# A change to a kernel

A Trainium2 kernel in raw Bass. Each change is traced through the code before it is run; then its result is given, and at the end why.

## The inputs

From the reference program:

~~~python
kernel_name = 'mk_sandwich_d1_jaxref_r2_701821'
_drawn_inputs = setup_inputs
def setup_inputs(seed: int=0):
    np.random.seed(seed)
    _w = jnp.asarray
    def _L0_attn_setup():
        import jax, jax.numpy as jnp
        import numpy as np
        B, S, H, NH = (8, 2048, 512, 16)
        HD = H // NH
        EPS_ATTN = 1e-06
        EPS_LN = 1e-12
        key = jax.random.key(seed)
        ks = jax.random.split(key, 10)
        s = 1.0 / np.sqrt(H)
        return {'input_tensor': jax.random.normal(ks[0], (B, S, H), dtype=jnp.float32), 'attention_mask': jnp.zeros((B, S), dtype=jnp.int32), 'Wq': jax.random.normal(ks[1], (H, H), dtype=jnp.float32) * s, 'bq': jnp.zeros((H,), dtype=jnp.float32), 'Wk': jax.random.normal(ks[2], (H, H), dtype=jnp.float32) * s, 'bk': jnp.zeros((H,), dtype=jnp.float32), 'Wv': jax.random.normal(ks[3], (H, H), dtype=jnp.float32) * s, 'bv': jnp.zeros((H,), dtype=jnp.float32), 'Wd': jax.random.normal(ks[4], (H, H), dtype=jnp.float32) * s, 'bd': jnp.zeros((H,), dtype=jnp.float32), 'gamma': jnp.ones((H,), dtype=jnp.float32), 'beta': jnp.zeros((H,), dtype=jnp.float32)}
    _L0_attn_in = _L0_attn_setup()
    def _L0_ffn_setup():
        import jax, jax.numpy as jnp
        import numpy as np
        B, N, D = (4, 1024, 512)
        SPARSITY = 0.01
        key = jax.random.key(seed)
        k1, k2, k3 = jax.random.split(key, 3)
        x = jax.random.normal(k1, (B, N, D), dtype=jnp.float32)
        spatial = jax.random.normal(k2, (D, D), dtype=jnp.float32) * 0.02
        freq = jnp.fft.fft(spatial, axis=-1)
        k = int(D * SPARSITY)
        mag = jnp.abs(freq)
        kth = jax.lax.top_k(mag, k)[0][:, -1:]
        w_sparse = jnp.where(mag >= kth, freq, 0.0 + 0j)
        bias = jax.random.normal(k3, (D,), dtype=jnp.float32) * 0.01
        return {'x': x, 'w_freq_real': jnp.real(w_sparse).astype(jnp.float32), 'w_freq_imag': jnp.imag(w_sparse).astype(jnp.float32), 'bias': bias}
    _L0_ffn_in = _L0_ffn_setup()
    _d = {'L0_attn_input_tensor': _L0_attn_in['input_tensor'], 'L0_attn_attention_mask': _L0_attn_in['attention_mask'], 'L0_attn_Wq': _L0_attn_in['Wq'], 'L0_attn_bq': _L0_attn_in['bq'], 'L0_attn_Wk': _L0_attn_in['Wk'], 'L0_attn_bk': _L0_attn_in['bk'], 'L0_attn_Wv': _L0_attn_in['Wv'], 'L0_attn_bv': _L0_attn_in['bv'], 'L0_attn_Wd': _L0_attn_in['Wd'], 'L0_attn_bd': _L0_attn_in['bd'], 'L0_attn_gamma': _L0_attn_in['gamma'], 'L0_attn_beta': _L0_attn_in['beta'], 'L0_ffn_w_freq_real': _L0_ffn_in['w_freq_real'], 'L0_ffn_w_freq_imag': _L0_ffn_in['w_freq_imag'], 'L0_ffn_bias': _L0_ffn_in['bias']}
    _x0 = _d['L0_attn_input_tensor']
    _d['L0_attn_input_tensor'] = jax.random.normal(jax.random.fold_in(jax.random.key(seed), 1), (8, 2048, 512), dtype=_x0.dtype)
    del _x0
    return _d
def setup_inputs(seed=0):
    import zlib
    import numpy as np
    out = dict(_drawn_inputs(seed))
    spreads = {'L0_attn_bq': (0.0, 2.0),
     'L0_attn_bk': (0.0, 2.0),
     'L0_attn_bv': (0.0, 0.1),
     'L0_attn_bd': (0.0, 0.1),
     'L0_attn_gamma': (1.0, 0.2),
     'L0_attn_beta': (0.0, 0.1)}
    factors = {'L0_attn_Wq': 8.0, 'L0_attn_Wk': 8.0, 'L0_attn_Wv': 4.908, 'L0_ffn_bias': 21.837}
    for name, (base, spread) in spreads.items():
        noise = np.random.default_rng([zlib.crc32(name.encode()), seed]).standard_normal(out[name].shape)
        drawn = base * np.exp(spread * noise) if base else spread * noise
        out[name] = jnp.asarray(drawn.astype(out[name].dtype))
    for name, factor in factors.items():
        out[name] = (out[name] * factor).astype(out[name].dtype)
    return out
~~~

## The kernel

This version passes the check below. Parts that the changes do not touch are left out, as marked.

~~~python
from contextlib import ExitStack
import concourse.bass as bass
from concourse import mybir
P = 128
TPG = 4
F32 = mybir.dt.float32
F32R = mybir.dt.float32r
I32 = mybir.dt.int32
U32 = mybir.dt.uint32
ALU = mybir.AluOpType
ACT = mybir.ActivationFunctionType
EPS_LN = 1e-5
EPS_INNER = 1e-12
EPS_ATTN = 1e-6
RSQRT_MAGIC = 1597463007
NEWTON = 3
def ticks(i, c):
    return c * 4 + (i - 3)
def two_back(i, c):
    return c * 4 - 4 if i < 2 else c * 4 + (i - 5)
def steps(b, i, c):
    return c * 4 + (i - 3) + b * 2
def back(i, c, n):
    return (i - n, c) if i >= n else (i - n + TPG, c - 1)
def wait(eng, sem, count):
    if isinstance(count, int) and count <= 0:
        return
    eng.wait_ge(sem, count + 1)
# ... lines 29 to 31 left out
def build(nc, x, wq, wk, wv, wd, bq, bk, bv, bd, gamma, beta, wr, wi, fbias, dft, consts, spread_f, out):
    ROWS, D = x.shape
    C = D // P
    B = 8
    NG = ROWS // (B * P * TPG)
    NH = 16
    GR = TPG * P
    assert C == 4 and NG == 4 and D == 512 and GR == 512
    with ExitStack() as ctx:
        def sb(name, shape, dt=F32):
            return ctx.enter_context(nc.sbuf_tensor(name, shape, dt))
        def sem(name):
            return ctx.enter_context(nc.semaphore(name))
# ... lines 45 to 62 left out
        ksum_h = sb("ksum_h", [P, C, NH])
# ... lines 64 to 71 left out
        own_head = cst[:, 3 * P:].rearrange("p (u h) -> p u h", h=NH)
# ... lines 73 to 107 left out
        banks = [ctx.enter_context(nc.psum_tensor(f"bank{i}", [P, D], F32)) for i in range(8)]
# ... lines 109 to 114 left out
        t_ps = banks[6:8]
# ... lines 116 to 130 left out
        xthi, rq_ok, eq_ok, rk_ok, ek_ok, khi_ok, x1hi_ok, kx_act, kvwhi, den_ok, zhi_ok, qhi_ok = by_act[:12]
# ... lines 132 to 134 left out
        ln1_ok, xtlo, q_ok, k1_ok, k_ok, klo_ok, ksum_ok, kx_dve, kv_ok, kvwlo, z_ok, zlo_ok, qp_ok, r1g_ok, h_ok = by_dve[:15]
        bn_ok, mv_ok, (rs_ok, nm_ok, rsy_ok, x3lo, fin_ok), x2_ok = by_dve[15:18], by_dve[18:21], by_dve[21:26], by_dve[26:]
        by_pe = made_by("q_ps kx_done ksum_ps kv_ps kvw_ps d_ps dt_ps zt_ps zb_done hs_done x3t_ps y_ps") + sems("x1t_ps") + sems("k_ps")
        q_ps, kx_done, ksum_ps, kv_ps, kvw_ps, d_ps, dt_ps, zt_ps, zb_done, hs_done, x3t_ps, y_ps = by_pe[:12]
        x1t_ps, k_ps = by_pe[12:16], by_pe[16:]
        def start(eng, made):
            for one in made:
                eng.sem_inc(one, 1)
# ... lines 143 to 145 left out
        def _(sp):
            start(sp, by_sp)
            def load_xa(i, c, first_row):
                wait(sp, x1f_ok[i], c - 1)
                sp.dma_start(xa[:, i, :], x[bass.ds(first_row + i * P, P), :]).then_inc(xa_in[i], 16)
            def load_xb(i, c, first_row):
                wait(sp, x2_ok[i], c - 1)
                sp.dma_start(xb[:, i, :], x[bass.ds(first_row + i * P, P), :]).then_inc(xb_in[i], 16)
            def store(i, c, first_row):
                wait(sp, fin_ok, ticks(i, c))
                sp.dma_start(out[bass.ds(first_row + i * P, P), :], x2[:, i, :]).then_inc(out_st[i], 16)
            for dst, src in ((wr_sb, chunked(wr)), (wi_sb, chunked(wi)), (cosm, chunked(dft[0])),
                             (sinm, chunked(dft[1])), (ncos, chunked(dft[2])), (cst[:], consts)):
                sp.dma_start(dst, src).then_inc(w_in, 16)
            for i in range(TPG):
                load_xa(i, 1, 0)
            for dst, src in ((gamma_bc[:], gamma), (beta_bc[:], beta), (bk1_bc[:], bk), (bv_bc[:], bv)):
                sp.dma_start(dst, src.partition_broadcast(P)).then_inc(w_in2, 16)
            sp.dma_start(bq_col[:], bq).then_inc(w_in2, 16)
            sp.dma_start(den_sb, spread_f).then_inc(w_in2, 16)
            sp.dma_start(w_vT[:], chunked(wv)).then_inc(w_in2, 16)
            sp.dma_start(w_dT[:], chunked(wd)).then_inc(w_in2, 16)
            sp.dma_start(x1f[:], chunked(wq)).then_inc(w_in3, 16)
            sp.wait_ge(split_done, 1)
            sp.dma_start(x1f[:], chunked(wk)).then_inc(w_in3, 16)
            sp.wait_ge(split_done, 2)
            sp.dma_start(x1f[:, 0, :], fbias.partition_broadcast(P)).then_inc(w_in3, 16)
            sp.dma_start(x1f[:, 1, :], bd.partition_broadcast(P)).then_inc(w_in3, 16)
            sp.wait_ge(setup_done, 1)
            for i in range(TPG):
                load_xa(i, 2, GR)
            def batch(b, last):
                row = b * (NG * GR)
                for i in range(TPG):
                    load_xb(i, b * NG + 1, row)
                for g in range(2, NG + 2):
                    wrapped = last and g >= NG
                    for i in range(TPG):
                        load_xa(i, b * NG + (g + 1), 0 if wrapped else row + g * GR)
                for k in range(NG * TPG + TPG):
                    g, i = divmod(k, TPG)
                    if k >= TPG:
                        store(i, b * NG + g, row + (g - 1) * GR)
                    if g + 1 < NG:
                        load_xb(i, b * NG + (g + 2), row + (g + 1) * GR)
            with sp.Fori(0, B - 1) as b:
                batch(b, False)
            batch(B - 1, True)
            for i in range(TPG):
                wait(sp, out_st[i], 16 * B * NG)
        @block.gpsimd
        def _(pool):
            start(pool, by_pool)
            pool.memset(eps_col[:, 0:1], EPS_LN).then_inc(pre, 1)
            pool.memset(eps_col[:, 1:2], EPS_INNER).then_inc(pre, 1)
            pool.memset(eps_col[:, 2:3], 1.0).then_inc(pre, 1)
            def x1lo(i, c):
                wait(pool, x1hi_ok, ticks(i, c))
                pool.tensor_tensor(x1_lo[i], x1f[:, i, :], x1_hi[i], ALU.subtract).then_inc(x1lo_ok[i], 1)
            def kacc(i, c, b):
                wait(pool, k_ok, ticks(i, c))
                wait(pool, kacc_zero, b + 1)
                if i:
                    wait(pool, kacc_ok, ticks(i - 1, c))
                else:
                    wait(pool, kacc_ok, c * 4 - 4)
                pool.tensor_tensor(k_acc[:], k_acc[:], k_f[:, i % 2, :], ALU.add).then_inc(kacc_ok, 1)
            def affine(i, c):
                wait(pool, n_ok, ticks(i, c))
                pool.tensor_tensor(h[:, i % 2, :], h[:, i % 2, :], gamma_bc[:], ALU.mult).then_inc(gam_ok, 1)
                wait(pool, gam_ok, ticks(i, c))
                pool.tensor_tensor(h[:, i % 2, :], h[:, i % 2, :], beta_bc[:], ALU.add).then_inc(gb_ok, 1)
            def q_low(i, c, g):
                wait(pool, qhi_ok, ticks(i, c))
                s = slice(i * P, (i + 1) * P)
                pool.tensor_tensor(act_T[:, 1, :, s], q_T[:, :, bass.ds(g * GR + i * P, P)], act_T[:, 0, :, s],
                                   ALU.subtract).then_inc(qlo_ok, 1)
            pool.wait_ge(pre, 3)
            pool.wait_ge(setup_done, 1)
            with pool.Fori(0, B) as b:
                wait(pool, kv_ps, b)
                pool.tensor_tensor(cols[:], eps_col[:, 0:2], eps_col[:, 0:2], ALU.add)
                pool.memset(k_acc[:], 0.0).then_inc(kacc_zero, 1)
                with pool.Fori(0, NG) as g:
                    c = pool.snap(b * NG + g + 1)
                    for i in range(TPG):
                        x1lo(i, c)
                    for i in range(TPG):
                        kacc(i, c, b)
                c0 = pool.snap(b * NG + 1)
                q_low(0, c0, 0)
                with pool.Fori(0, NG - 1) as g:
                    c = pool.snap(b * NG + g + 1)
                    for i in range(3):
                        q_low(i + 1, c, g)
                        affine(i, c)
                    q_low(0, c + 1, g + 1)
                    affine(3, c)
                c3 = pool.snap(b * NG + NG)
                for i in range(3):
                    q_low(i + 1, c3, NG - 1)
                    affine(i, c3)
                affine(3, c3)
        @block.scalar
        def _(act):
            start(act, by_act)
            def copy(dst, src):
                return act.activation(dst, src, ACT.Copy)
            def make_x1f(i, c):
                wait(act, ln1_ok, c)
                wait(act, x1t_ps[i], c - 1)
                wait(act, x1lo_ok[i], c - 1)
                act.activation(x1f[:, i, :], xa[:, i, :], ACT.Identity, bias=nm1[:, i:i + 1], scale=r1[:, i:i + 1]).then_inc(x1f_ok[i], 1)
            def xt_hi(i, c):
                wait(act, x1t_ps[i], c)
                wait(act, k_ps[i], c - 1)
                copy(act_T[:, 0, :, i * P:(i + 1) * P], t_ps[i % 2][:].rearrange("p (c n) -> p c n", c=C)).then_inc(xthi, 1)
            def exp_q(u, c, q_banks=mm_ps * 2):
                wait(act, q_ps, ticks(u, c))
                wait(act, q_ok, two_back(u, c))
                act.activation(e_q[:, u % 2, :], q_banks[u][:], ACT.Relu, bias=nbq_col[:, u:u + 1], scale=-1.0).then_inc(rq_ok, 1)
                wait(act, rq_ok, ticks(u, c))
                act.activation(e_q[:, u % 2, :], e_q[:, u % 2, :], ACT.Exp, scale=-1.0).then_inc(eq_ok, 1)
            def split_x1(i, c, b):
                wait(act, kx_done, c * 4 - 4)
                wait(act, y_ps, b * (NG * TPG))
                wait(act, x1f_ok[i], c)
                copy(x1_hi[i], x1f[:, i, :]).then_inc(x1hi_ok, 1)
            def exp_k(i, c):
                wait(act, k1_ok, ticks(i, c))
                wait(act, k_ok, two_back(i, c))
                act.activation(e_k[:, i % 2, :], k1[:, i % 2, :], ACT.Relu, bias=eps_col[:, 2:3], scale=-1.0).then_inc(rk_ok, 1)
                wait(act, rk_ok, ticks(i, c))
                act.activation(e_k[:, i % 2, :], e_k[:, i % 2, :], ACT.Exp, scale=-1.0).then_inc(ek_ok, 1)
            def split_k(i, c):
                wait(act, k_ok, ticks(i, c))
                wait(act, kx_done, two_back(i, c))
                copy(k_hi[:, i % 2, :], k_f[:, i % 2, :]).then_inc(khi_ok, 1)
            def copy_den(c):
                wait(act, d_ps, c)
                wait(act, dt_ps, c - 1)
                copy(den_sb, den_ps[0:NH, :]).then_inc(den_ok, 1)
            def z_hi(c):
                wait(act, zt_ps, c)
                wait(act, zb_done, c * 4 - 4)
                copy(z_hl[:, 0, :], den_ps[0:NH, :]).then_inc(zhi_ok, 1)
            def q_hi(i, c, g, before):
                wait(act, qp_ok, c * 4)
                wait(act, hs_done, before)
                copy(act_T[:, 0, :, i * P:(i + 1) * P], q_T[:, :, bass.ds(g * GR + i * P, P)]).then_inc(qhi_ok, 1)
            def root(j, i, c):
                wait(act, mv_ok[j], ticks(i, c))
                eps = 0 if j else 1
                act.activation(sd[:, j:j + 1], mv[:, j, 1:2], ACT.Sqrt, bias=eps_col[:, eps:eps + 1]).then_inc(sd_ok[j], 1)
            def normalise(j, dst, src, done):
                act.activation(dst, src, ACT.Identity, bias=nm[:, j:j + 1], scale=rs[:, j:j + 1]).then_inc(done, 1)
            def make_n(i):
                normalise(0, h[:, i % 2, :], h[:, i % 2, :], n_ok)
            def make_u(i):
                normalise(1, h[:, i % 2, :], h[:, i % 2, :], u_ok)
            def make_x3(i, c):
                wait(act, x3t_ps, two_back(i, c))
                normalise(2, x3[:, i % 2, :], x2[:, i, :], x3_ok)
            def x3_hi(i, c):
                wait(act, x3t_ps, ticks(i, c))
                wait(act, y_ps, two_back(i, c))
                copy(x3_T[:, i % 2, 0, :, :], t_ps[i % 2][:].rearrange("p (c n) -> p c n", c=C)).then_inc(x3hi, 1)
            def y_root(i, c):
                wait(act, y_ps, ticks(i, c))
                act.activation(junk, mm_ps[i % 2][:], ACT.Square, accum_out=ssq[:, i % 2:i % 2 + 1]).then_inc(ysq_ok, 1)
                wait(act, ysq_ok, ticks(i, c))
                act.activation(sd_y[:, i % 2:i % 2 + 1], ssq[:, i % 2:i % 2 + 1], ACT.Sqrt, bias=eps_col[:, 0:1], scale=1.0 / D).then_inc(sdy_ok, 1)
# ... lines 318 to 320 left out
                copy(w[:, 0], x1f[:]).then_inc(split_hi, 1)
            for n in range(C):
                act.wait_ge(m1_ps, 2 * n + 1)
                copy(p_T[:, n, :], banks[0 + 2 * (n % 2)][:]).then_inc(m1_act, 1)
            for n in range(C):
                act.wait_ge(m2_c, n + 1)
                copy(w_m[:, 0, n, :], work[:, 4 + n, :]).then_inc(m2_hi, 1)
            act.wait_ge(setup_done, 1)
            for i in range(TPG):
                make_x1f(i, 1)
            for i in range(TPG):
                xt_hi(i, 1)
            def phase1(c, b, more, first=False):
                q_banks = banks[0:4] if first else mm_ps * 2
                exp_q(0, c, q_banks)
                exp_q(1, c, q_banks)
                split_x1(0, c, b)
                split_x1(1, c, b)
                exp_q(2, c, q_banks)
                if first:
                    make_x1f(0, c + 1)
                    make_x1f(1, c + 1)
                split_x1(2, c, b)
                split_x1(3, c, b)
                exp_q(3, c, q_banks)
                if not first:
                    make_x1f(0, c + 1)
                    make_x1f(1, c + 1)
                for i in range(TPG):
                    exp_k(i, c)
                    if i < 2:
                        make_x1f(i + 2, c + 1)
                    if more:
                        xt_hi(i, c + 1)
                    split_k(i, c)
            def slot(i, c, b, prev, coming=None, den=None):
                one, two, three, four = (back(i, c, n) if prev or i >= n else None for n in (1, 2, 3, 4))
                if coming is not None:
                    q_hi(*coming)
                if den is not None and prev:
                    copy_den(den)
                if two:
                    root(2, *two)
                if three:
                    x3_hi(*three)
                root(0, i, c)
                if one:
                    root(1, *one)
                if four:
                    y_root(*four)
                wait(act, nm_ok, steps(b, i, c))
                make_n(i)
                if den is not None and not prev:
                    copy_den(den)
                if one:
                    make_u(one[0])
                if two:
                    make_x3(*two)
            def phase2(c, b, g, prev, more):
                done = c * 4 - 4
                slot(0, c, b, prev, (1, c, g, done), c + 1 if more else None)
                if more:
                    z_hi(c + 1)
                slot(1, c, b, prev, (2, c, g, done))
                slot(2, c, b, prev, (3, c, g, done))
                slot(3, c, b, prev, (0, c + 1, g + 1, c * 4 - 3) if more else None)
            def phase2_end(c, b):
                wait(act, hs_done, c * 4)
                for i in range(TPG):
                    xt_hi(i, c + 1)
                root(2, 2, c)
                root(1, 3, c)
                wait(act, nm_ok, steps(b, 0, c + 1))
                make_u(3)
                make_x3(2, c)
                x3_hi(1, c)
                root(2, 3, c)
                wait(act, nm_ok, steps(b, 1, c + 1))
                make_x3(3, c)
                y_root(0, c)
                x3_hi(2, c)
                y_root(1, c)
                x3_hi(3, c)
                y_root(2, c)
                y_root(3, c)
            with act.Fori(0, B) as b:
                phase1(act.snap(b * NG + 1), b, True, True)
                with act.Fori(1, NG - 1) as g:
                    phase1(act.snap(b * NG + g + 1), b, True)
                c3 = act.snap(b * NG + NG)
                phase1(c3, b, False)
                wait(act, kx_done, c3 * 4)
                for j in (0, 2):
                    copy(kx_T[:, j, :], kx_ps[j][:]).then_inc(kx_act, 1)
                c0 = act.snap(b * NG + 1)
                copy_den(c0)
                for u in range(C):
                    if u == 2:
                        z_hi(c0)
                    wait(act, kvw_ps, b * C + (u + 1))
                    copy(kvw[:, 0, u, :], kvw_banks[u][:]).then_inc(kvwhi, 1)
                q_hi(0, c0, 0, c0 * 4 - 4)
                phase2(c0, b, 0, False, True)
                with act.Fori(1, NG - 1) as g:
                    phase2(act.snap(b * NG + g + 1), b, g, True, True)
                c3 = act.snap(b * NG + NG)
                phase2(c3, b, NG - 1, True, False)
                phase2_end(c3, b)
        @block.vector
        def _(dve):
            start(dve, by_dve)
            dve.wait_ge(w_in2, 16 * 8)
            dve.tensor_scalar(bk1_bc[:], bk1_bc[:], 1.0, None, ALU.add)
            dve.tensor_scalar(bq1_col[:], bq_col[:], 1.0, None, ALU.add)
            dve.tensor_scalar(nbq_col[:], bq_col[:], -1.0, None, ALU.mult)
            dve.wait_ge(w_in, 16 * 6)
            dve.tensor_tensor(cols[:, 0:1], ident[:, 0:1], ident[:, 1:2], ALU.add)
            dve.tensor_tensor(cols[:, 1:2], ident[:, 2:3], ident[:, 3:4], ALU.add).then_inc(cols_ok, 1)
            dve.wait_ge(cols_ok, 1)
            for n in range(2):
                dve.tensor_scalar(pick[:, n, :], ones, cols[:, n:n + 1], None, ALU.mult)
            dve.tensor_copy(spread[:], den_sb.rearrange("h (u n) -> h u n", u=C))
            for n, w in enumerate((w_qT, w_kT)):
# ... lines 444 to 476 left out
            LN1_STEPS = 2 + 3 * NEWTON + 2
            def ln1_finish(c, g=None):
                n = [0]
                def step(ins):
# ... lines 481 to 500 left out
                dve.scalar_tensor_tensor(out=nm1[:], in0=mv1[:, :, 0], scalar=-1.0, in1=r1[:], op0=ALU.mult,
                                         op1=ALU.mult).then_inc(ln1_ok, 1)
            def xt_lo(i, c):
                wait(dve, xthi, ticks(i, c))
                s = slice(i * P, (i + 1) * P)
                dve.tensor_tensor(act_T[:, 1, :, s], t_ps[i % 2][:].rearrange("p (c n) -> p c n", c=C),
                                  act_T[:, 0, :, s], ALU.subtract).then_inc(xtlo, 1)
            def q_feature(u, c, g, q_banks=mm_ps * 2):
                wait(dve, eq_ok, ticks(u, c))
                dve.scalar_tensor_tensor(out=q_T[:, u, bass.ds(g * GR, GR)], in0=q_banks[u][:], scalar=bq1_col[:, u:u + 1],
                                         in1=e_q[:, u % 2, :], op0=ALU.add, op1=ALU.max).then_inc(q_ok, 1)
            def k_bias(i, c):
                wait(dve, k_ps[i], c)
                wait(dve, ek_ok, two_back(i, c))
                dve.tensor_tensor(k1[:, i % 2, :], mm_ps[i % 2][:], bk1_bc[:], ALU.add).then_inc(k1_ok, 1)
            def k_feature(i, c):
                wait(dve, ek_ok, ticks(i, c))
# ... lines 518 to 520 left out
            def k_low(i, c):
                wait(dve, khi_ok, ticks(i, c))
                dve.tensor_tensor(k_lo[:, i % 2, :], k_f[:, i % 2, :], k_hi[:, i % 2, :], ALU.subtract).then_inc(klo_ok, 1)
            def phase1(c, g, more, first=False):
                if first:
                    for u in range(C):
                        q_feature(u, c, g, banks[0:4])
                else:
                    for i in range(TPG):
                        ln1_stats(i, c + 1)
                    q_feature(0, c, g)
                    ln1_finish(c + 1, g)
                    for u in range(1, C):
                        q_feature(u, c, g)
                k_bias(0, c)
                for i in range(TPG):
                    k_feature(i, c)
                    if more:
                        xt_lo(i, c + 1)
                    if i + 1 < TPG:
                        k_bias(i + 1, c)
                    k_low(i, c)
            def invert(c):
                wait(dve, dt_ps, c)
                wait(dve, zt_ps, c - 1)
                dve.reciprocal(z_row[:, :, 0:NH], zrow_ps[:, 0:TPG * NH].rearrange("p (t h) -> p t h", h=NH)).then_inc(z_ok, 1)
            def z_low(c):
                wait(dve, zhi_ok, c)
                dve.tensor_tensor(z_hl[:, 1, :], den_ps[0:NH, :], z_hl[:, 0, :], ALU.subtract).then_inc(zlo_ok, 1)
            def q_scaled(u, c, g):
                wait(dve, zb_done, ticks(u, c))
                rows = bass.ds(g * GR, GR)
                dve.tensor_tensor(q_T[:, u, rows], zb_ps[u % 2][:], q_T[:, u, rows], ALU.mult).then_inc(qp_ok, 1)
            def residual(i, c):
                wait(dve, hs_done, ticks(i, c))
                dve.wait_ge(xb_in[i], c * 16)
                wait(dve, r1g_ok, c)
                dve.scalar_tensor_tensor(out=h[:, i % 2, :], in0=xb[:, i, :], scalar=r1_g[:, i:i + 1], in1=hs_ps[i % 2][:],
                                         op0=ALU.mult, op1=ALU.add).then_inc(h_ok, 1)
            def stats_of(j, src):
                dve.bn_stats(bn[:, j, :], src).then_inc(bn_ok[j], 1)
            def moments(j, i, c):
                wait_apart(dve, bn_ok[j], ticks(i, c), pre, 3)
                dve.bn_aggr(mv[:, j, :], bn[:, j, :]).then_inc(mv_ok[j], 1)
            def scales(first, end, root_of, tile, step):
                wait(dve, sd_ok[root_of], tile)
                dve.reciprocal(rs[:, first:end], sd[:, first:end]).then_inc(rs_ok, 1)
                wait(dve, rs_ok, step)
                dve.scalar_tensor_tensor(out=nm[:, first:end], in0=mv[:, first:end, 0], scalar=-1.0, in1=rs[:, first:end],
                                         op0=ALU.mult, op1=ALU.mult).then_inc(nm_ok, 1)
            def add_x(i, c):
                wait(dve, u_ok, ticks(i, c))
                wait(dve, out_st[i], c * 16 - 16)
                dve.tensor_tensor(x2[:, i, :], xb[:, i, :], h[:, i % 2, :], ALU.add).then_inc(x2_ok[i], 1)
            def x3_low(i, c):
                wait(dve, x3hi, ticks(i, c))
                dve.tensor_tensor(x3_T[:, i % 2, 1, :, :], t_ps[i % 2][:].rearrange("p (c n) -> p c n", c=C),
                                  x3_T[:, i % 2, 0, :, :], ALU.subtract).then_inc(x3lo, 1)
            def finish(i, c):
                wait(dve, sdy_ok, ticks(i, c))
                dve.reciprocal(rs_y[:, i % 2:i % 2 + 1], sd_y[:, i % 2:i % 2 + 1]).then_inc(rsy_ok, 1)
                wait(dve, rsy_ok, ticks(i, c))
                dve.scalar_tensor_tensor(out=x2[:, i, :], in0=mm_ps[i % 2][:], scalar=rs_y[:, i % 2:i % 2 + 1],
                                         in1=x2[:, i, :], op0=ALU.mult, op1=ALU.add).then_inc(fin_ok, 1)
            def stats_u(i, c):
                wait(dve, gb_ok, ticks(i, c))
                stats_of(1, h[:, i % 2, :])
            def stats_x2(i, c):
                wait(dve, x2_ok[i], c)
                stats_of(2, x2[:, i, :])
            def slot(i, c, b, prev, z=None, scaled=()):
                one, two, three, four = (back(i, c, n) if prev or i >= n else None for n in (1, 2, 3, 4))
                if two:
                    add_x(*two)
                    wait(dve, x2_ok[two[0]], two[1])
                residual(i, c)
                if two:
                    stats_of(2, x2[:, two[0], :])
                wait(dve, h_ok, ticks(i, c))
                stats_of(0, h[:, i % 2, :])
                if one:
                    stats_u(*one)
                if two:
                    moments(2, *two)
                moments(0, i, c)
                if one:
                    moments(1, *one)
                if z is not None and prev:
                    invert(z)
                if three:
                    x3_low(*three)
                if one:
                    scales(0, 3 if two else 2, 1, ticks(*one), steps(b, i, c))
                else:
                    scales(0, 1, 0, ticks(i, c), steps(b, i, c))
                if z is not None and not prev:
                    invert(z)
                for q in scaled:
                    q_scaled(*q)
                if four:
                    finish(*four)
            def phase2(c, b, g, prev, more):
                dve.tensor_copy(r1_g[:], r1_all[:, bass.ds(g * TPG, TPG)]).then_inc(r1g_ok, 1)
                slot(0, c, b, prev, c + 1 if more else None)
                if more:
                    z_low(c + 1)
                slot(1, c, b, prev, None, [(u, c + 1, g + 1) for u in (0, 1)] if more else ())
                slot(2, c, b, prev, None, [(u, c + 1, g + 1) for u in (2, 3)] if more else ())
                slot(3, c, b, prev)
            def phase2_end(c, b):
                xt_lo(0, c + 1)
                add_x(2, c)
                stats_x2(2, c)
                for i in range(1, TPG):
                    xt_lo(i, c + 1)
                stats_u(3, c)
                moments(2, 2, c)
                moments(1, 3, c)
                scales(1, 3, 1, ticks(3, c), steps(b, 0, c + 1))
                for i in range(2):
                    ln1_stats(i, c + 2)
                x3_low(1, c)
                add_x(3, c)
                stats_x2(3, c)
                moments(2, 3, c)
                ln1_stats(2, c + 2)
                scales(2, 3, 2, ticks(3, c), steps(b, 1, c + 1))
                ln1_stats(3, c + 2)
                finish(0, c)
                x3_low(2, c)
                ln1_finish(c + 2, 0)
                finish(1, c)
                x3_low(3, c)
                finish(2, c)
                finish(3, c)
            for i in range(TPG):
                ln1_stats(i, 1)
            ln1_finish(1)
            for i in range(TPG):
                xt_lo(i, 1)
            for i in range(TPG):
                ln1_stats(i, 2)
            ln1_finish(2, 0)
            with dve.Fori(0, B) as b:
                phase1(dve.snap(b * NG + 1), 0, True, True)
                with dve.Fori(1, NG - 1) as g:
                    phase1(dve.snap(b * NG + g + 1), g, True)
                c3 = dve.snap(b * NG + NG)
                phase1(c3, NG - 1, False)
                wait(dve, kx_done, c3 * 4)
                for j in (1, 3):
                    dve.tensor_copy(kx_T[:, j, :], kx_ps[j][:]).then_inc(kx_dve, 1)
                mask4 = head_mask.unsqueeze(1).broadcast_to([P, C, P])
                wait(dve, ksum_ps, b + 1)
                dve.scalar_tensor_tensor(out=ksum_h[:], in0=t_ps[1][:, 0:C * NH].rearrange("p (u h) -> p u h", h=NH), scalar=EPS_ATTN,
                                         in1=own_head, op0=ALU.add, op1=ALU.mult).then_inc(ksum_ok, 1)
                c0 = dve.snap(b * NG + 1)
                wait(dve, kv_ps, b + 1)
                dve.tensor_tensor(kv_T[:], t_ps[0][:].rearrange("p (c n) -> p c n", c=C), mask4, ALU.mult).then_inc(kv_ok, 1)
                invert(c0)
                for u in range(C):
                    if u == 2:
                        z_low(c0)
                        q_scaled(0, c0, 0)
                        q_scaled(1, c0, 0)
                    wait(dve, kvwhi, b * C + (u + 1))
                    dve.tensor_tensor(kvw[:, 1, u, :], kvw_banks[u][:], kvw[:, 0, u, :], ALU.subtract).then_inc(kvwlo, 1)
                q_scaled(2, c0, 0)
                q_scaled(3, c0, 0)
                phase2(c0, b, 0, False, True)
                with dve.Fori(1, NG - 1) as g:
                    phase2(dve.snap(b * NG + g + 1), b, g, True, True)
                c3 = dve.snap(b * NG + NG)
                phase2(c3, b, NG - 1, True, False)
                phase2_end(c3, b)
        @block.tensor
        def _(pe):
            start(pe, by_pe)
            def split_product(dst, left_hi, left_lo, right_hi, right_lo, start, stop, **kw):
                pe.matmul(dst, left_hi, right_hi, start=start, stop=False, **kw)
                pe.matmul(dst, left_hi, right_lo, start=False, stop=False, **kw)
# ... lines 702 to 723 left out
            def transpose_x1(i, c):
                wait(pe, x1f_ok[i], c)
                wait(pe, xtlo, two_back(i, c))
                for j in range(C):
                    mm = pe.transpose(t_ps[i % 2][:, j * P:(j + 1) * P], x1f[:, i, j * P:(j + 1) * P], ident)
                mm.then_inc(x1t_ps[i], 1)
            def project_q(u, c, first=False):
                wait(pe, xtlo, c * 4)
                if first:
                    wait(pe, h_ok, c * 4 - 4)
                    wait(pe, qp_ok, c * 4 - 4)
                elif u < 2:
                    wait(pe, k1_ok, c * 4 - 4)
                else:
                    wait(pe, q_ok, ticks(u - 2, c))
                for j in range(C):
                    o = slice(u * P, (u + 1) * P)
                    mm = split_product((banks[u] if first else mm_ps[u % 2])[:], w_qT[:, 0, j, o], w_qT[:, 1, j, o], act_T[:, 0, j, :], act_T[:, 1, j, :],
                                       j == 0, j == C - 1)
                mm.then_inc(q_ps, 1)
            def project_k(i, c, first):
                if i < 2 and first:
                    wait(pe, k1_ok, c * 4 - 4)
# ... lines 747 to 755 left out
                mm.then_inc(k_ps[i], 1)
            def outer_kx(i, c, first):
                wait(pe, x1lo_ok[i], c)
                wait(pe, klo_ok, ticks(i, c))
                if first:
                    wait(pe, q_ok, c * 4)
                for j in range(C):
                    o = slice(j * P, (j + 1) * P)
                    mm = split_product(kx_ps[j][:], x1_hi[i][:, o], x1_lo[i][:, o], k_hi[:, i % 2, :], k_lo[:, i % 2, :],
                                       first, False, skip_group_check=True)
                mm.then_inc(kx_done, 1)
            def phase1(c, first, more):
                if not first:
                    project_q(0, c)
                    outer_kx(2, c - 1, False)
                    project_q(1, c)
                    outer_kx(3, c - 1, False)
                    project_q(2, c)
                    project_q(3, c)
                project_k(0, c, first)
                if more:
                    transpose_x1(0, c + 1)
                project_k(1, c, first)
                if more:
                    transpose_x1(1, c + 1)
                project_k(2, c, first)
                if more:
                    transpose_x1(2, c + 1)
                outer_kx(0, c, first)
                project_k(3, c, first)
                if more:
                    transpose_x1(3, c + 1)
                outer_kx(1, c, False)
            def denominators(c, g):
                wait(pe, qp_ok, c * 4 - 4)
                for u in range(C):
                    mm = pe.matmul(den_ps[0:NH, :], ksum_h[:, u, :], q_T[:, u, bass.ds(g * GR, GR)], start=(u == 0), stop=(u == C - 1))
                mm.then_inc(d_ps, 1)
            def turn_denominators(c):
                wait(pe, den_ok, c)
                pe.matmul(zrow_ps[:, 0:NH], ident, ones[:, 0:NH], start=True, stop=True)
                for t in range(TPG):
                    mm = pe.transpose(zrow_ps[:, t * NH:(t + 1) * NH], den_sb[:, t * P:(t + 1) * P], ident[0:NH, 0:NH])
                mm.then_inc(dt_ps, 1)
            def turn_back(c):
                wait(pe, z_ok, c)
                for t in range(TPG):
                    mm = pe.transpose(den_ps[:, t * P:(t + 1) * P], z_row[:, t, :], ident)
                mm.then_inc(zt_ps, 1)
            def spread_z(u, c):
                wait(pe, zlo_ok, c)
                if u >= 2:
                    wait(pe, qp_ok, ticks(u - 2, c))
                pe.matmul(zb_ps[u % 2][:], spread[:, u, :], z_hl[:, 0, :], start=True, stop=False)
                pe.matmul(zb_ps[u % 2][:], spread[:, u, :], z_hl[:, 1, :], start=False, stop=True).then_inc(zb_done, 1)
            def attention(i, c):
                wait(pe, qlo_ok, ticks(i, c))
                wait(pe, h_ok, two_back(i, c))
                pe.matmul(hs_ps[i % 2][:], pick[:, 1, :], bias_rows[:], start=True, stop=False)
                for u in range(C):
                    s = slice(i * P, (i + 1) * P)
                    mm = split_product(hs_ps[i % 2][:], act_T[:, 0, u, s], act_T[:, 1, u, s], kvw[:, 0, u, :], kvw[:, 1, u, :],
                                       False, u == C - 1)
                mm.then_inc(hs_done, 1)
            def transpose_x3(i, c):
                wait(pe, x3_ok, ticks(i, c))
                wait(pe, x3lo, two_back(i, c))
                for j in range(C):
                    mm = pe.transpose(t_ps[i % 2][:, j * P:(j + 1) * P], x3[:, i % 2, j * P:(j + 1) * P], ident)
                mm.then_inc(x3t_ps, 1)
            def ffn(i, c):
                wait(pe, x3lo, ticks(i, c))
                wait(pe, fin_ok, two_back(i, c))
                pe.matmul(mm_ps[i % 2][:], pick[:, 0, :], bias_rows[:], start=True, stop=False)
                for j in range(C):
                    mm = split_product(mm_ps[i % 2][:], x3_T[:, i % 2, 0, j, :], x3_T[:, i % 2, 1, j, :], w_m[:, 0, j, :], w_m[:, 1, j, :],
                                       False, j == C - 1)
                mm.then_inc(y_ps, 1)
            def phase2(c, g, prev, more):
                if more and prev:
                    denominators(c + 1, g + 1)
                for i in range(TPG):
                    attention(i, c)
                    if more:
                        if i == 0:
                            if not prev:
                                denominators(c + 1, g + 1)
                            turn_denominators(c + 1)
                        elif i < 3:
                            spread_z(2 * i - 2, c + 1)
                            spread_z(2 * i - 1, c + 1)
                    if prev or i == 3:
                        transpose_x3(*back(i, c, 3))
                    if prev:
                        ffn(i, c - 1)
                    if more and i == 0:
                        turn_back(c + 1)
            def phase2_end(c):
                wait(pe, x3lo, c * 4 - 3)
                for i in range(TPG):
                    transpose_x1(i, c + 1)
                wait(pe, xtlo, c * 4 + 4)
                transpose_x3(1, c)
                project_q(0, c + 1, True)
                ffn(0, c)
                transpose_x3(2, c)
                project_q(1, c + 1, True)
                ffn(1, c)
                transpose_x3(3, c)
                ffn(2, c)
                project_q(2, c + 1, True)
                ffn(3, c)
                project_q(3, c + 1, True)
            pe.wait_ge(setup_done, 1)
            for i in range(TPG):
                transpose_x1(i, 1)
            for u in range(C):
                project_q(u, 1, True)
            with pe.Fori(0, B) as b:
                phase1(pe.snap(b * NG + 1), True, True)
                with pe.Fori(1, NG - 1) as g:
                    phase1(pe.snap(b * NG + g + 1), False, True)
                c3 = pe.snap(b * NG + NG)
                phase1(c3, False, False)
                outer_kx(2, c3, False)
                outer_kx(3, c3, False)
                wait(pe, kacc_ok, c3 * 4)
                wait(pe, xtlo, c3 * 4)
                for u in range(C):
                    mm = pe.matmul(t_ps[1][:, u * NH:(u + 1) * NH], k_acc[:, u * P:(u + 1) * P], ones[:, 0:NH], start=True, stop=True)
                mm.then_inc(ksum_ps, 1)
                wait(pe, kx_act, b * 2 + 2)
                wait(pe, kx_dve, b * 2 + 2)
                wait(pe, ksum_ok, b + 1)
                c0 = pe.snap(b * NG + 1)
                denominators(c0, 0)
                for u in range(C):
                    o = slice(u * P, (u + 1) * P)
                    for j in range(C):
                        pe.matmul(t_ps[0][:, o], w_vT[:, j, o], kx_T[:, j, o], start=(j == 0), stop=False)
                    mm = pe.matmul(t_ps[0][:, o], bv_bc[:, o], k_acc[:, o], start=False, stop=True)
                mm.then_inc(kv_ps, 1)
                turn_denominators(c0)
                wait(pe, kv_ok, b + 1)
                for u in range(C):
                    if u == 2:
                        turn_back(c0)
                    if u == 3:
                        spread_z(0, c0)
                        spread_z(1, c0)
                    pe.matmul(kvw_banks[u][:], kv_T[:, u, :], w_dT[:, u, :], start=True, stop=True).then_inc(kvw_ps, 1)
                spread_z(2, c0)
                spread_z(3, c0)
                wait(pe, kvwlo, b * C + C)
                phase2(c0, 0, False, True)
                with pe.Fori(1, NG - 1) as g:
                    phase2(pe.snap(b * NG + g + 1), g, True, True)
                c3 = pe.snap(b * NG + NG)
                phase2(c3, NG - 1, True, False)
                phase2_end(c3)
def constants():
    import numpy as np
    d = 512
    jk = np.outer(np.arange(d), np.arange(d)) % d
    cos, sin = np.cos(2 * np.pi * jk / d), np.sin(2 * np.pi * jk / d)
    dft = np.stack([cos, sin, -cos]).astype(np.float32)
    own = (np.arange(d) // 32)[:, None] == np.arange(16)[None, :]
    head = np.arange(P) // 32
    consts = np.concatenate([np.eye(P), head[:, None] == head[None, :], np.ones((P, P)),
                             own.reshape(4, P, 16).transpose(1, 0, 2).reshape(P, 64)], axis=1).astype(np.float32)
    return dft, np.ascontiguousarray(consts), np.ascontiguousarray(own.T.astype(np.float32))
def kernel(**inputs):
# ... lines 928 to 942 left out
    aps = {n: nc.dram_tensor(f"{n}_dram", v.shape, F32, kind="ExternalInput").ap() for n, v in arrays.items()}
    out = nc.dram_tensor("out_dram", x.shape, F32, kind="ExternalOutput").ap()
# ... lines 945 to 948 left out
~~~

## The check

Each version is built for the chip and then run in the instruction-level simulator with its race detector on. The run must end, and the outputs must be finite and agree with the reference within bounds. A version can fail by a data race, a semaphore race, a deadlock, NaN or inf, wrong values, a read of memory that it has not written, or a refusal by the build. The simulator fills memory that was never written with NaN and refuses most reads of bytes that still belong to an earlier tile.

## Change 1, to the kernel above

~~~diff
--- before.py
+++ after.py
@@ -246,6 +246,8 @@
                     q_low(i + 1, c3, NG - 1)
                     affine(i, c3)
                 affine(3, c3)
+            for i in range(2):
+                x1lo(i, B * NG + 1)
         @block.scalar
         def _(act):
             start(act, by_act)
@@ -266,9 +268,10 @@
                 act.activation(e_q[:, u % 2, :], q_banks[u][:], ACT.Relu, bias=nbq_col[:, u:u + 1], scale=-1.0).then_inc(rq_ok, 1)
                 wait(act, rq_ok, ticks(u, c))
                 act.activation(e_q[:, u % 2, :], e_q[:, u % 2, :], ACT.Exp, scale=-1.0).then_inc(eq_ok, 1)
-            def split_x1(i, c, b):
+            def split_x1(i, c, after_phase2=False):
                 wait(act, kx_done, c * 4 - 4)
-                wait(act, y_ps, b * (NG * TPG))
+                if after_phase2:
+                    wait(act, hs_done if i < 2 else y_ps, c * 4 - 4)
                 wait(act, x1f_ok[i], c)
                 copy(x1_hi[i], x1f[:, i, :]).then_inc(x1hi_ok, 1)
             def exp_k(i, c):
@@ -330,20 +333,26 @@
                 make_x1f(i, 1)
             for i in range(TPG):
                 xt_hi(i, 1)
-            def phase1(c, b, more, first=False):
+            for i in range(2):
+                split_x1(i, 1)
+            for i in range(2):
+                make_x1f(i, 2)
+            def phase1(c, more, first=False):
                 q_banks = banks[0:4] if first else mm_ps * 2
                 exp_q(0, c, q_banks)
                 exp_q(1, c, q_banks)
-                split_x1(0, c, b)
-                split_x1(1, c, b)
-                exp_q(2, c, q_banks)
                 if first:
-                    make_x1f(0, c + 1)
-                    make_x1f(1, c + 1)
-                split_x1(2, c, b)
-                split_x1(3, c, b)
-                exp_q(3, c, q_banks)
-                if not first:
+                    exp_q(2, c, q_banks)
+                    split_x1(2, c, True)
+                    split_x1(3, c, True)
+                    exp_q(3, c, q_banks)
+                else:
+                    split_x1(0, c)
+                    split_x1(1, c)
+                    exp_q(2, c)
+                    split_x1(2, c)
+                    split_x1(3, c)
+                    exp_q(3, c)
                     make_x1f(0, c + 1)
                     make_x1f(1, c + 1)
                 for i in range(TPG):
@@ -378,16 +387,15 @@
                     make_x3(*two)
             def phase2(c, b, g, prev, more):
                 done = c * 4 - 4
-                slot(0, c, b, prev, (1, c, g, done), c + 1 if more else None)
-                if more:
-                    z_hi(c + 1)
-                slot(1, c, b, prev, (2, c, g, done))
-                slot(2, c, b, prev, (3, c, g, done))
-                slot(3, c, b, prev, (0, c + 1, g + 1, c * 4 - 3) if more else None)
+                coming = [(1, c, g, done), (2, c, g, done), (3, c, g, done), (0, c + 1, g + 1, c * 4 - 3) if more else None]
+                for i in range(TPG):
+                    slot(i, c, b, prev, coming[i], c + 1 if more and i == 0 else None)
+                    if more and i == 0:
+                        z_hi(c + 1)
+                    if not more:
+                        wait(act, hs_done, ticks(i, c))
+                        xt_hi(i, c + 1)
             def phase2_end(c, b):
-                wait(act, hs_done, c * 4)
-                for i in range(TPG):
-                    xt_hi(i, c + 1)
                 root(2, 2, c)
                 root(1, 3, c)
                 wait(act, nm_ok, steps(b, 0, c + 1))
@@ -397,29 +405,34 @@
                 root(2, 3, c)
                 wait(act, nm_ok, steps(b, 1, c + 1))
                 make_x3(3, c)
+                split_x1(0, c + 1, True)
+                split_x1(1, c + 1, True)
                 y_root(0, c)
                 x3_hi(2, c)
                 y_root(1, c)
                 x3_hi(3, c)
+                make_x1f(0, c + 2)
                 y_root(2, c)
+                make_x1f(1, c + 2)
                 y_root(3, c)
             with act.Fori(0, B) as b:
-                phase1(act.snap(b * NG + 1), b, True, True)
+                phase1(act.snap(b * NG + 1), True, True)
                 with act.Fori(1, NG - 1) as g:
-                    phase1(act.snap(b * NG + g + 1), b, True)
+                    phase1(act.snap(b * NG + g + 1), True)
                 c3 = act.snap(b * NG + NG)
-                phase1(c3, b, False)
+                phase1(c3, False)
                 wait(act, kx_done, c3 * 4)
-                for j in (0, 2):
+                for j in (2, 0):
                     copy(kx_T[:, j, :], kx_ps[j][:]).then_inc(kx_act, 1)
                 c0 = act.snap(b * NG + 1)
                 copy_den(c0)
                 for u in range(C):
-                    if u == 2:
-                        z_hi(c0)
+                    if u == 3:
+                        q_hi(0, c0, 0, c0 * 4 - 4)
                     wait(act, kvw_ps, b * C + (u + 1))
                     copy(kvw[:, 0, u, :], kvw_banks[u][:]).then_inc(kvwhi, 1)
-                q_hi(0, c0, 0, c0 * 4 - 4)
+                    if u == 0:
+                        z_hi(c0)
                 phase2(c0, b, 0, False, True)
                 with act.Fori(1, NG - 1) as g:
                     phase2(act.snap(b * NG + g + 1), b, g, True, True)
@@ -624,15 +637,15 @@
                 slot(0, c, b, prev, c + 1 if more else None)
                 if more:
                     z_low(c + 1)
-                slot(1, c, b, prev, None, [(u, c + 1, g + 1) for u in (0, 1)] if more else ())
-                slot(2, c, b, prev, None, [(u, c + 1, g + 1) for u in (2, 3)] if more else ())
-                slot(3, c, b, prev)
+                else:
+                    xt_lo(0, c + 1)
+                for i in range(1, TPG):
+                    slot(i, c, b, prev, None, [(u, c + 1, g + 1) for u in (2 * i - 2, 2 * i - 1)] if more and i < 3 else ())
+                    if not more:
+                        xt_lo(i, c + 1)
             def phase2_end(c, b):
-                xt_lo(0, c + 1)
                 add_x(2, c)
                 stats_x2(2, c)
-                for i in range(1, TPG):
-                    xt_lo(i, c + 1)
                 stats_u(3, c)
                 moments(2, 2, c)
                 moments(1, 3, c)
@@ -667,26 +680,25 @@
                     phase1(dve.snap(b * NG + g + 1), g, True)
                 c3 = dve.snap(b * NG + NG)
                 phase1(c3, NG - 1, False)
+                wait(dve, ksum_ps, b + 1)
+                dve.scalar_tensor_tensor(out=ksum_h[:], in0=t_ps[1][:, 0:C * NH].rearrange("p (u h) -> p u h", h=NH), scalar=EPS_ATTN,
+                                         in1=own_head, op0=ALU.add, op1=ALU.mult).then_inc(ksum_ok, 1)
                 wait(dve, kx_done, c3 * 4)
                 for j in (1, 3):
                     dve.tensor_copy(kx_T[:, j, :], kx_ps[j][:]).then_inc(kx_dve, 1)
                 mask4 = head_mask.unsqueeze(1).broadcast_to([P, C, P])
-                wait(dve, ksum_ps, b + 1)
-                dve.scalar_tensor_tensor(out=ksum_h[:], in0=t_ps[1][:, 0:C * NH].rearrange("p (u h) -> p u h", h=NH), scalar=EPS_ATTN,
-                                         in1=own_head, op0=ALU.add, op1=ALU.mult).then_inc(ksum_ok, 1)
                 c0 = dve.snap(b * NG + 1)
                 wait(dve, kv_ps, b + 1)
                 dve.tensor_tensor(kv_T[:], t_ps[0][:].rearrange("p (c n) -> p c n", c=C), mask4, ALU.mult).then_inc(kv_ok, 1)
                 invert(c0)
                 for u in range(C):
-                    if u == 2:
-                        z_low(c0)
-                        q_scaled(0, c0, 0)
-                        q_scaled(1, c0, 0)
                     wait(dve, kvwhi, b * C + (u + 1))
                     dve.tensor_tensor(kvw[:, 1, u, :], kvw_banks[u][:], kvw[:, 0, u, :], ALU.subtract).then_inc(kvwlo, 1)
-                q_scaled(2, c0, 0)
-                q_scaled(3, c0, 0)
+                    if u == 0:
+                        z_low(c0)
+                    if u < 2:
+                        q_scaled(2 * u, c0, 0)
+                        q_scaled(2 * u + 1, c0, 0)
                 phase2(c0, b, 0, False, True)
                 with dve.Fori(1, NG - 1) as g:
                     phase2(dve.snap(b * NG + g + 1), b, g, True, True)
@@ -845,15 +857,17 @@
                             spread_z(2 * i - 2, c + 1)
                             spread_z(2 * i - 1, c + 1)
                     if prev or i == 3:
+                        if not more and i:
+                            wait(pe, xtlo, ticks(i - 1, c + 1))
                         transpose_x3(*back(i, c, 3))
                     if prev:
                         ffn(i, c - 1)
                     if more and i == 0:
                         turn_back(c + 1)
+                    if not more:
+                        wait(pe, x3lo, ticks(i, c) - 4)
+                        transpose_x1(i, c + 1)
             def phase2_end(c):
-                wait(pe, x3lo, c * 4 - 3)
-                for i in range(TPG):
-                    transpose_x1(i, c + 1)
                 wait(pe, xtlo, c * 4 + 4)
                 transpose_x3(1, c)
                 project_q(0, c + 1, True)
@@ -878,17 +892,18 @@
                 c3 = pe.snap(b * NG + NG)
                 phase1(c3, False, False)
                 outer_kx(2, c3, False)
-                outer_kx(3, c3, False)
                 wait(pe, kacc_ok, c3 * 4)
                 wait(pe, xtlo, c3 * 4)
                 for u in range(C):
                     mm = pe.matmul(t_ps[1][:, u * NH:(u + 1) * NH], k_acc[:, u * P:(u + 1) * P], ones[:, 0:NH], start=True, stop=True)
                 mm.then_inc(ksum_ps, 1)
-                wait(pe, kx_act, b * 2 + 2)
-                wait(pe, kx_dve, b * 2 + 2)
+                outer_kx(3, c3, False)
+                wait(pe, kx_act, b * 2 + 1)
                 wait(pe, ksum_ok, b + 1)
                 c0 = pe.snap(b * NG + 1)
                 denominators(c0, 0)
+                wait(pe, kx_act, b * 2 + 2)
+                wait(pe, kx_dve, b * 2 + 2)
                 for u in range(C):
                     o = slice(u * P, (u + 1) * P)
                     for j in range(C):
@@ -898,14 +913,12 @@
                 turn_denominators(c0)
                 wait(pe, kv_ok, b + 1)
                 for u in range(C):
-                    if u == 2:
+                    if u == 1:
                         turn_back(c0)
-                    if u == 3:
-                        spread_z(0, c0)
-                        spread_z(1, c0)
+                    if u >= 2:
+                        spread_z(2 * u - 4, c0)
+                        spread_z(2 * u - 3, c0)
                     pe.matmul(kvw_banks[u][:], kv_T[:, u, :], w_dT[:, u, :], start=True, stop=True).then_inc(kvw_ps, 1)
-                spread_z(2, c0)
-                spread_z(3, c0)
                 wait(pe, kvwlo, b * C + C)
                 phase2(c0, 0, False, True)
                 with pe.Fori(1, NG - 1) as g:
~~~

### Trace

1. Hunks in order.
- Pool tail: two `x1lo(i, B*NG+1)` calls after the batch loop.
- `split_x1`: the unconditional `y_ps` wait becomes `hs_done` (tiles 0, 1) or `y_ps` (tiles 2, 3), only with `after_phase2`.
- ACT prologue and `phase1`: tiles 0 and 1 of a batch's first group are split, and tiles 0 and 1 of `x1f` of its second group made, before `phase1`.
- ACT `phase2`: `xt_hi(i, c+1)` moves behind each slot of the last group.
- ACT `phase2_end`: gains two `split_x1` and two `make_x1f`.
- ACT batch body: kx copies in order (2, 0); `z_hi` after u = 0; `q_hi` before copy 3.
- DVE: `xt_lo` moves into the slots; ksum goes before the kx copies; `z_low` and `q_scaled` move earlier.
- PE: `transpose_x1` moves into `phase2`; ksum goes before `outer_kx(3)`; `denominators(c0)` starts after one `kx_act`; `turn_back` and `spread_z` move earlier.

2. Is the Pool tail needed, and does it balance? In batch 7, c = 32, `make_x1f(0, 34)` waits `x1lo_ok[0]` for 33. That tick comes from the tail, which needs `x1hi_ok` at ticks(0,33) = 129, given by `split_x1(0, 33, True)` earlier on ACT. For b < 7 the next Pool batch supplies it: its `wait(pool, kv_ps, b)` is met by a finished product, and `x1lo(0)`, `x1lo(1)` precede the tile 2 that belongs to the next `phase1`. The counts balance.

3. Order on `x1hi_ok`: the prologue gives tiles 0, 1 (ticks 1, 2) and `phase1(first)` gives 2, 3. Later groups give 0 to 3, then `phase2_end` gives 0, 1 of c+1. The order stays monotone, so `ticks(i, c)` still names the right tile.

4. Prologue: `split_x1(0, 1)` waits kx_done 0, which returns at once, and `x1f_ok[0]` 1. `make_x1f(0, 2)` needs ln1_ok 2, x1t 1 and x1lo 1. DVE reaches `ln1_finish(2, 0)` after `xt_lo(.,1)`, whose `xthi` ticks ACT has already issued. SP loads xa for c = 2 after `x1f_ok` 1 and `setup_done`. Nothing here depends on a later ACT instruction.

5. May `x1f[0]` be rewritten inside `phase2_end`? Group c+1 of `x1f` was made in `phase1(c3)` and stays live through phase 2, so no phase-2 scratch can be sharing it in the passing kernel. The new write waits on `x1t_ps[0]` c+1 (PE has read) and `x1lo_ok[0]` c+1 (Pool has read, itself after the ACT copy). `ln1_ok` c+2 comes from `ln1_finish(c+2, 0)`, behind `x3_low(2,c)`, whose `x3_hi(2)` ACT issues first. `finish(0,c)` needs `y_root(0,c)`, also earlier on ACT. No cycle.

6. Do `x1_hi[0..1]` and `x1_lo[0..1]` overlap something that ffn still reads after `hs_done`? The allocation lines are left out. The old wait on `y_ps` shows that some tile shares a phase-2 buffer; the new split by tile says 0 and 1 share at most what attention reads. The printed lines cannot settle this; it remains the main open risk.

7. PE in the last group, c = c3, t_ps traffic.
- i = 0: `transpose_x3(1,c-1)` uses t_ps[1]; `ffn(0,c-1)`; wait x3lo ticks(0,c)-4 = 4c-7 = ticks(0,c-1); `transpose_x1(0,c+1)` into t_ps[0], whose last reader was that x3lo.
- i = 1: wait xtlo ticks(0,c+1), then `transpose_x3(2,c-1)` into t_ps[0]; x3lo ticks(1,c-1), then x1(1) into t_ps[1].
- i = 2: xtlo of tile 1, then x3(3,c-1) into t_ps[1]; x3lo ticks(2,c-1), then x1(2) into t_ps[0].
- i = 3: xtlo of tile 2, x3(0,c) into t_ps[0]; x3lo ticks(3,c-1), then x1(3) into t_ps[1].
- `phase2_end`: xtlo 4c+4, then x3(1,c) into t_ps[1].
Each bank is fully read before its next write, so no PSUM collision of the kind the Trainium skill's PSUM page describes.

8. Do these waits close a loop? PE i = 1 waits `xt_lo(0,c+1)`, behind DVE slot 0 and ACT `xt_hi(0)`. ACT slot 0 needs x3t of (1,c-1) and y of (0,c-1), both issued by PE at i = 0; x1t[0] likewise. DVE slot 1 `x3_low(2,c-1)` needs `x3_hi(2,c-1)`, which needs PE i = 1, which needs only DVE slot 0. For i = 3, `x3_ok` of (0,c) is from ACT slot 2, while `ffn(3,c-1)` needs x3lo from DVE slot 2. Acyclic.

9. `act_T` columns: `xt_hi(i)` waits `hs_done` ticks(i,c), so attention(i) has read both halves of column block i. `xt_lo(i)` follows `xthi`. `q_hi(i+1)` of slot i touches another block, and no `q_hi` for the next group is issued when `more` is false. Sound.

10. ksum moved: PE waits `kacc_ok` 4·c3 and `xtlo` before writing t_ps[1]; `kacc(3)` needs only k_ok. `outer_kx(3)` needs klo, which DVE issues before its ksum wait. `phase1` on ACT splits k tile 3 without needing ksum. No deadlock.

11. `denominators(c0)` after `kx_act` b*2+1: which kx bank is den_ps? The bank assignments are left out. They can be narrowed: t_ps, mm_ps and hs_ps each run beside `spread_z` in phase 2 with no mutual wait, so zb_ps takes the other two of eight, as must den_ps and zrow_ps, since `denominators` waits `qp_ok`. `for j in (2, 0)` makes j = 2 the first release. That suits den_ps on kx_ps[2], and zrow_ps is still protected by the full `kx_dve` wait before `turn_denominators`. Plausible, not proved. Its other operands: `ksum_ok` follows every q_feature on DVE.

12. Kvw section, b = 0. PE: kvw 0, `turn_back` (z_ok from `invert`), kvw 1, spread 0, 1 (zlo), kvw 2, spread 2, 3 (qp of 0, 1), kvw 3. ACT: copy 0, `z_hi`, copy 1, copy 2, `q_hi` (qp_ok 4), copy 3. DVE: lo 0, `z_low`, q_scaled 0, 1, lo 1, q_scaled 2, 3, lo 2, lo 3. Each wait points to something issued earlier: spread 2 needs q_scaled(0); q_scaled(2) needs spread 2, preceded by kvw 2, which has no wait; `q_hi` needs q_scaled(3), after lo 1, which needs copy 1.

13. Could a kvw bank be a zb bank, now that spread comes sooner? In the old order `turn_back` and `spread_z(1)` would have met unread kvw data or destroyed zt, so the passing version already excludes it.

14. `q_hi(0)` before kvw copy 3: `act_T` was last read by `project_k`, finished before `kx_done` 4·c3, on which ACT has waited. Closed by that wait.

15. Weighing: every traced wait and count holds. The riskiest new accesses are the early `x1_hi`/`x1_lo` writes, closed only by `hs_done if i < 2 else y_ps` together with an unseen layout, and `den_ps` after a single `kx_act`. If either layout differs, a data race would come first. The forecast is a pass.

Verdict before the run: it passes the check (chance of passing: 77 in 100).

### Result

The version passed the check.

## Why change 1 passed

A near version deadlocked:

~~~text
DeadlockException: Deadlock detected!
simulate(): machine quiescent with 13 timeline(s) still parked — deadlock:
  The program has branches, so an instruction said to be still to come may never run.
  Core 0: ACT is stuck at I-1524 (Activation, kernel.py:258): x1lo_ok0 (Sem134) is 33 and must be >= 34. Everything found on this core that adds to it has run; PL I-524 (TensorTensor, kernel.py:204) is the last in program order.
  Core 0: SP is stuck at I-475 (DMACopy, kernel.py:156): fin_ok (Sem188) is 127 and must be >= 128. DVE I-2375 (TensorScalarPtr, kernel.py:594) adds 1 on each pass of its loop, and DVE is stuck in that loop at I-2840; 11 more instructions would add to it.
[cut]
~~~

From that version to this one:

~~~diff
--- before.py
+++ after.py
@@ -247,4 +247,6 @@
                     affine(i, c3)
                 affine(3, c3)
+            for i in range(2):
+                x1lo(i, B * NG + 1)
         @block.scalar
         def _(act):
~~~

The easiest break is the last batch. The change puts `make_x1f(0, c + 2)` into `phase2_end`, which also runs with c = 32, where it waits `x1lo_ok[0]` for 33, that is `wait_ge` 34 because `start` has added 1. Pool's batch loop calls `x1lo(0, c)` for c = 1 to 32 only, so the semaphore ends at 33. For earlier batches the next Pool batch gives the missing tick; after batch 7 there is none. `x1lo(i, B * NG + 1)` for i = 0, 1 supplies it, and it can run because `split_x1(0, c + 1, True)` on ACT stands before the `make_x1f`.

The near version lacks just those two lines. Its message says `x1lo_ok0` "is 33 and must be >= 34" with every increment already run. ACT never reaches `y_root(2, c)`, so `finish(2, 32)` cannot run. `fin_ok` stays at 1 + 126 = 127, while the store of tile 2 needs 128, as SP reports. The deciding rule comes from the code's counts and the message: a wait for a count that the loop's own trips never reach needs a further increment. The bank and buffer layout is unprinted; the run's pass, race detector on, found no conflict there in the simulator.

On a chip. No chip run of this version is shown, and a pass in the simulator leaves that open.

The trace in hindsight. Step 2 decided it, with the right ticks 33 and 129.

Step 8, "needs only DVE slot 0", is false: PE at i = 1 also waits `x3_ok` for (2, c-1), made in ACT slot 0, and `qlo_ok` from Pool; no cycle follows. Step 10, "kacc(3) needs only k_ok", is false: `kacc` also waits `kacc_zero` and `kacc_ok`. Step 13, "would have met unread kvw data", fails for `spread_z(1)` and kvw 0 and 1: the old `z_low` came after both their lows. It holds for kvw 2.

Steps 6 and 11 rested on unprinted layouts, step 14 partly on `project_k`; step 13's exclusion leans on step 11's guess. The passing run settles these doubts for the simulator only.

To carry over. When a change moves work for the next group ahead of a loop's end, count its waits in the final trip: if that work runs in the final trip too, each tick that the next trip would have supplied needs another producer, here one after the loop, and that producer's own waits must be met earlier.
